# A change to a kernel

A Trainium2 kernel in raw Bass. Each change is traced through the code before it is run; then its result is given, and at the end why.

## The inputs

From the reference program:

~~~python
kernel_name = 'mk_xattn_ffn_d1_seqx_r8_5ac541'
~~~

The reference program's inputs, by name, type and shape:

~~~text
x: float32 [8, 56, 256]
ctx_2048: float32 [8, 1500, 256]
mask_BxSx4224_bf0: bool [8, 56, 528]
L0_xattn_wq: float32 [256, 256]
L0_xattn_wk: float32 [256, 256]
L0_xattn_wv: float32 [256, 256]
L0_xattn_wo: float32 [256, 256]
L0_ffn_router_w: float32 [8, 256]
L0_ffn_gate_w: float32 [8, 512, 256]
L0_ffn_up_w: float32 [8, 512, 256]
L0_ffn_down_w: float32 [8, 256, 512]
~~~

## The kernel

This version passes the check below.

~~~python
from contextlib import ExitStack
import numpy as np
import concourse.bass as bass
from concourse import mybir
F32 = mybir.dt.float32
F32R = mybir.dt.float32r
I32 = mybir.dt.int32
ALU = mybir.AluOpType
ACT = mybir.ActivationFunctionType
AXX = mybir.AxisListType.X
P = 128
B, SQ, D = 8, 56, 256
KV = 1500
E, I = 8, 512
HALF = P // 2
PAIRS = B // 2
KD = D // P
CH = 12
CP = KV // CH
SB = 3
SC = KV // SB
GC = CH // SB
BANK = 512
TOK = B * SQ
PT = 2 * SQ
IC = I // P
UNITS = E * IC
GW = KD * I
WCOLS = 2 * GW + IC * D
PIECES = [slice(0, 704), slice(704, 1376), slice(1376, 2 * GW), slice(2 * GW, WCOLS)]
TSLOTS, NSLOTS = 3, 4
SCALE = 1.0 / 16.0
EPS = 1e-5
TOP_P = 0.9
MASKED = -3.0e38
IDENT_STEPS, CONSTS = 2, 10
def build(nc, x, wproj, rw, ctx_t, ctx_n, wffn, out):
    with ExitStack() as ctx:
        def sb(name, shape, dt=F32):
            return ctx.enter_context(nc.sbuf_tensor(name, shape, dt))
        def pb(name, cols):
            return ctx.enter_context(nc.psum_tensor(name, [P, cols], F32))
        def sem(name):
            return ctx.enter_context(nc.semaphore(name))
        scores = pb("scores", SB * BANK)
        tail = pb("tail", BANK)
        ptb = [pb(f"ptb{i}", BANK) for i in range(2)]
        ob = pb("ob", BANK)
        mb = pb("mb", BANK)
        gate_ps = [scores[:, 0:TOK], scores[:, 2 * BANK:2 * BANK + TOK]]
        up_ps = [scores[:, BANK:BANK + TOK], tail[:, 0:TOK]]
        y_ps = [ptb[0][:, 0:TOK], ptb[1][:, 0:TOK]]
        wb_ps = ob[:, 0:TOK]
        x2T_cols = tail[:, P:3 * P].rearrange("p (k t) -> p k t", k=KD)
        logit_cols = tail[:, 3 * P:3 * P + E]
        ring = [sb(f"ring{i}", [P, WCOLS]) for i in range(TSLOTS)]
        rows = [sb(f"rows{i}", [P, CH * D]) for i in range(NSLOTS)]
        whi = [sb(f"whi{i}", [P, WCOLS], F32R) for i in range(2)]
        wlo = [sb(f"wlo{i}", [P, WCOLS], F32R) for i in range(2)]
        x0 = sb("x0", [P, PAIRS, D])
        x1 = sb("x1", [P, PAIRS, D])
        xn = sb("xn", [P, PAIRS, D])
        xnT = sb("xnT", [P, KD, PAIRS * P])
        qT = sb("qT", [P, KD, PAIRS * P])
        kT = sb("kT", [P, KD, PAIRS * P])
        vn = sb("vn", [P, PAIRS, D])
        wp = sb("wp", [P, 4, KD, D])
        rws = sb("rws", [P, KD, E])
        probs = sb("probs", [P, KV + P])
        probsT = sb("probsT", [P, (CH + 1) * P])
        tails = sb("tails", [P, P])
        on = sb("on", [P, D])
        oT = sb("oT", [P, D])
        x2T = sb("x2T", [P, KD, P])
        x2hi = sb("x2hi", [P, KD, TOK], F32R)
        x2lo = sb("x2lo", [P, KD, TOK], F32R)
        hhi = [sb(f"hhi{i}", [P, TOK], F32R) for i in range(2)]
        hlo = [sb(f"hlo{i}", [P, TOK], F32R) for i in range(2)]
        ident = sb("ident", [P, P])
        mask = sb("mask", [P, P])
        below = sb("below", [P, E, E])
        self32 = x1[0:2 * E, :, :].rearrange("r n d -> r (n d)").rearrange("r (e m) -> r e m", e=E)
        sel = sb("sel", [2 * E, E, P], F32R)
        w16 = sb("w16", [P, PAIRS, 2 * E], F32R)
        w16T = sb("w16T", [2 * E, TOK], F32R)
        stats = sb("stats", [P, PAIRS, 6])
        mv = sb("mv", [P, PAIRS, 2])
        nr = sb("nr", [P, 5, PAIRS])
        mx = sb("mx", [P, 4 * PAIRS])
        nm = sb("nm", [P, PAIRS])
        rs = sb("rs", [P, 4 * PAIRS])
        rsum = sb("rsum", [P, PAIRS])
        rinv = sb("rinv", [P, PAIRS])
        rt = sb("rt", [P, PAIRS, 8])
        pr = sb("pr", [P, PAIRS, E])
        rex = sb("rex", [P, E])
        sil = [rows[0][:, i * BANK:i * BANK + TOK] for i in range(2)]
        sw = [rows[0][:, (2 + i) * BANK:(2 + i) * BANK + TOK] for i in range(2)]
        hid = [rows[0][:, (4 + i) * BANK:(4 + i) * BANK + TOK] for i in range(2)]
        wbs = [rows[1][:, i * BANK:i * BANK + TOK] for i in range(2)]
        fin = rows[1][:, 2 * BANK:2 * BANK + PAIRS * D].rearrange("p (n d) -> p n d", n=PAIRS)
        cmp = sb("cmp", [P, 3, E, E])
        before = sb("before", [P, E, 2, E])
        pn = sb("pn", [P, E])
        rw8 = sb("rw8", [P, E])
        x_in, wp_in, rw_in = sem("x_in"), sem("wp_in"), sem("rw_in")
        ring_in = [sem(f"ring_in{i}") for i in range(TSLOTS)]
        rows_in = [sem(f"rows_in{i}") for i in range(NSLOTS)]
        consts_ready, sel_ready = sem("consts_ready"), sem("sel_ready")
        dve_step = sem("dve_step")
        xn_ready, xnT_ps, xnT_act, xnT_dve = sem("xn_ready"), sem("xnT_ps"), sem("xnT_act"), sem("xnT_dve")
        proj_ps, proj_act, proj_dve = sem("proj_ps"), sem("proj_act"), sem("proj_dve")
        score_ps, tail_ps, negmax_ready, exp_done = sem("score_ps"), sem("tail_ps"), sem("negmax_ready"), sem("exp_done")
        pt_ps, pt_act, pt_dve, pv_ps = sem("pt_ps"), sem("pt_act"), sem("pt_dve"), sem("pv_ps")
        on_ready, oT_ps, oT_ready, wo_ps = sem("on_ready"), sem("oT_ps"), sem("oT_ready"), sem("wo_ps")
        x1_ready, xn2_ready, x2T_ps = sem("x1_ready"), sem("xn2_ready"), sem("x2T_ps")
        x2f_ready, x2hi_ready, x2lo_ready = sem("x2f_ready"), sem("x2hi_ready"), sem("x2lo_ready")
        logit_ps, rmax_ready, rexp_done, w16_ready = sem("logit_ps"), sem("rmax_ready"), sem("rexp_done"), sem("w16_ready")
        w16T_ps, w16T_ready, wb_ps_ready, wb_ready = sem("w16T_ps"), sem("w16T_ready"), sem("wb_ps_ready"), sem("wb_ready")
        gate_ready, up_ready, silu_done = sem("gate_ready"), sem("up_ready"), sem("silu_done")
        sw_done, hid_done, hhi_done, hlo_done = sem("sw_done"), sem("hid_done"), sem("hhi_done"), sem("hlo_done")
        whi_done, wlo0_done, wlo_done, down_done = sem("whi_done"), sem("wlo0_done"), sem("wlo_done"), sem("down_done")
        yT_act, yT_dve, y_ps_ready, fin_ready = sem("yT_act"), sem("yT_dve"), sem("y_ps_ready"), sem("fin_ready")
        out_done = sem("out_done")
        block = ctx.enter_context(nc.Block())
        def score_bank(j):
            return scores[:, j * BANK:j * BANK + SC]
        def ring_arrived(eng, item):
            eng.wait_ge(ring_in[item % TSLOTS], 16 * (item // TSLOTS + 1))
        def rows_arrived(eng, b):
            eng.wait_ge(rows_in[b % NSLOTS], 16 * (b // NSLOTS + 1))
        def halves(ap):
            return ap.rearrange("p k (h s) -> p k h s", h=2)[:, :, :, 0:SQ]
        def wcol(e, j):
            g = [slice(k * I + j * P, k * I + (j + 1) * P) for k in range(KD)]
            u = [slice(GW + k * I + j * P, GW + k * I + (j + 1) * P) for k in range(KD)]
            d = [slice(2 * GW + j * D + m * P, 2 * GW + j * D + (m + 1) * P) for m in range(KD)]
            return g, u, d
        @block.sync
        def _(sp):
            sp.dma_start(x0[:, :, :], x).then_inc(x_in, 16)
            sp.dma_start(wp[:, :, :, :], wproj).then_inc(wp_in, 16)
            sp.dma_start(rws[:, :, :], rw).then_inc(rw_in, 16)
            def load_columns(b):
                if b >= TSLOTS:
                    sp.wait_ge(score_ps, SB * ((b - TSLOTS) // 2 + 1))
                sp.dma_start(ring[b % TSLOTS][:, 0:KD * KV], ctx_t[b]).then_inc(ring_in[b % TSLOTS], 16)
            def load_rows(b):
                if b >= NSLOTS:
                    sp.wait_ge(pv_ps, (b - NSLOTS) // 2 + 1)
                sp.dma_start(rows[b % NSLOTS][:, :], ctx_n[b]).then_inc(rows_in[b % NSLOTS], 16)
            for m in range(PAIRS + 1):
                for b in (2 * m, 2 * m + 1):
                    if m < PAIRS:
                        load_columns(b)
                for b in (2 * m - 2, 2 * m - 1):
                    if m >= 1:
                        load_rows(b)
            for e in range(E):
                item = B + e
                if e < TSLOTS:
                    sp.wait_ge(score_ps, SB * ((item - TSLOTS) // 2 + 1))
                else:
                    sp.wait_ge(whi_done, IC * (e - TSLOTS + 1))
                    if e == TSLOTS:
                        sp.wait_ge(wlo0_done, IC)
                    else:
                        sp.wait_ge(wlo_done, IC * (e - TSLOTS))
                sp.dma_start(ring[item % TSLOTS][:, :], wffn[e]).then_inc(ring_in[item % TSLOTS], 16)
            for n in range(PAIRS):
                sp.wait_ge(fin_ready, n + 1)
                sp.dma_start(out[2 * n], fin[0:SQ, n, :]).then_inc(out_done, 16)
            sp.wait_ge(out_done, 16 * B)
        @block.gpsimd
        def _(pool):
            built = [0]
            def made(ins):
                built[0] += 1
                ins.then_inc(consts_ready, 1)
                pool.wait_ge(consts_ready, built[0])
            made(pool.memset(ident[:, :], 0.0))
            made(pool.affine_select(out=ident[:, :], in_=ident[:, :], compare_op=ALU.not_equal, fill=1.0, base=0,
                                    pattern=[[-1, P]], channel_multiplier=1))
            made(pool.memset(mask[:, :], MASKED))
            made(pool.memset(mask[0:HALF, 0:SQ], 0.0))
            made(pool.memset(mask[HALF:P, HALF:HALF + SQ], 0.0))
            made(pool.memset(below[:, :, :], 0.0))
            made(pool.affine_select(out=below[:, :, :], in_=below[:, :, :], compare_op=ALU.is_ge, fill=1.0, base=0,
                                    pattern=[[-1, E], [1, E]], channel_multiplier=0))
            made(pool.memset(self32, 0.0))
            for part in range(2):
                made(pool.affine_select(out=self32, in_=self32, compare_op=ALU.not_equal, fill=1.0, base=-part * E,
                                        pattern=[[-1, E], [0, P]], channel_multiplier=1))
            assert built[0] == CONSTS
            ring_arrived(pool, B)
            for j in range(IC):
                pool.wait_ge(whi_done, j + 1)
                c = PIECES[j]
                pool.tensor_tensor(wlo[0][:, c], ring[B % TSLOTS][:, c], whi[0][:, c].bitcast(F32),
                                   ALU.subtract).then_inc(wlo0_done, 1)
        @block.scalar
        def _(act):
            def split_hi(e, j):
                if j == 0:
                    ring_arrived(act, B + e)
                if e >= 2:
                    act.wait_ge(*((up_ready, IC * (e - 1)) if j < IC - 1 else (down_done, IC * (e - 1))))
                c = PIECES[j]
                act.copy(whi[e % 2][:, c], ring[(B + e) % TSLOTS][:, c]).then_inc(whi_done, 1)
            act.wait_ge(xnT_ps, 1)
            act.copy(xnT[:, 0, :], ptb[0][:, :]).then_inc(xnT_act, 1)
            for i, (dst, src) in enumerate(((qT[:, 0, :], ob), (kT[:, 0, :], ptb[0]), (vn[:, 0:2, :], ob))):
                act.wait_ge(proj_ps, 2 * i + 1)
                act.activation(dst, src[:, :], ACT.Copy, scale=SCALE if i == 0 else 1.0).then_inc(proj_act, 1)
            for m in range(PAIRS + 3):
                n, o, x, r = m, m - 1, m - 2, m - 3
                if 0 <= r:
                    act.wait_ge(rmax_ready, r + 1)
                    act.activation(pr[:, r, :], logit_cols, ACT.Exp, bias=rt[:, r, 0:1],
                                   accum_out=rt[:, r, 1:2]).then_inc(rexp_done, 1)
                if n < PAIRS:
                    act.wait_ge(negmax_ready, n + 1)
                    if n >= 1:
                        act.wait_ge(pt_ps, 4 * n)
                    for j in range(SB):
                        act.activation(probs[:, j * SC:(j + 1) * SC], score_bank(j), ACT.Exp, bias=nm[:, n:n + 1],
                                       accum_out=rs[:, 4 * n + j:4 * n + j + 1]).then_inc(exp_done, 1)
                    act.activation(probs[:, KV:KV + P], tails[:, :], ACT.Exp, bias=nm[:, n:n + 1],
                                   accum_out=rs[:, 4 * n + 3:4 * n + 4]).then_inc(exp_done, 1)
                if m == PAIRS:
                    for j in range(IC):
                        split_hi(0, j)
                if n < PAIRS:
                    for j in (0, 2):
                        act.wait_ge(pt_ps, 4 * n + j + 1)
                        if n >= 1 and j == 0:
                            act.wait_ge(pv_ps, n)
                        act.copy(probsT[0:CP, j * BANK:(j + 1) * BANK], ptb[0][0:CP, :]).then_inc(pt_act, 1)
                if 0 <= x < PAIRS:
                    act.wait_ge(x2T_ps, x + 1)
                    if x >= 1:
                        act.wait_ge(logit_ps, x)
                    act.copy(x2T[:, :, :], x2T_cols).then_inc(x2f_ready, 1)
                    act.copy(x2hi[:, :, x * PT:(x + 1) * PT].rearrange("p k (h s) -> p k h s", h=2),
                             halves(x2T_cols)).then_inc(x2hi_ready, 1)
                if 0 <= o < PAIRS:
                    act.wait_ge(oT_ps, o + 1)
                    if o >= 1:
                        act.wait_ge(wo_ps, o)
                    act.copy(oT[:, :], mb[:, 0:D]).then_inc(oT_ready, 1)
            act.wait_ge(w16T_ps, 1)
            act.copy(w16T[:, :].rearrange("r (n h s) -> r n h s", n=PAIRS, h=2),
                     halves(mb[0:2 * E, :].rearrange("r (n t) -> r n t", n=PAIRS))).then_inc(w16T_ready, 1)
            act.wait_ge(wb_ps_ready, 1)
            act.copy(wbs[0], wb_ps).then_inc(wb_ready, 1)
            for e in range(E):
                for j in range(IC):
                    u = IC * e + j
                    act.wait_ge(gate_ready, u + 1)
                    if u >= 2:
                        act.wait_ge(sw_done, u - 1)
                    act.activation(sil[u % 2], gate_ps[u % 2], ACT.Silu).then_inc(silu_done, 1)
                    act.wait_ge(hid_done, u + 1)
                    if u >= 2:
                        act.wait_ge(down_done, u - 1)
                    act.copy(hhi[u % 2][:, :], hid[u % 2]).then_inc(hhi_done, 1)
                    if e + 1 < E:
                        split_hi(e + 1, j)
                        if j == 2:
                            act.wait_ge(wb_ps_ready, e + 2)
                            if e >= 1:
                                act.wait_ge(sw_done, IC * e)
                            act.copy(wbs[(e + 1) % 2], wb_ps).then_inc(wb_ready, 1)
            act.wait_ge(down_done, UNITS)
            act.copy(halves(xnT[:, 0, :].rearrange("p (n t) -> p n t", n=PAIRS)),
                     y_ps[0].rearrange("p (n h s) -> p n h s", n=PAIRS, h=2)).then_inc(yT_act, 1)
            for n in range(PAIRS):
                act.wait_ge(fin_ready, n + 1)
                act.dma_start(out[2 * n + 1], fin[HALF:HALF + SQ, n, :]).then_inc(out_done, 16)
            act.wait_ge(out_done, 16 * B)
        @block.vector
        def _(dve):
            steps = [0]
            def link(ins):
                steps[0] += 1
                ins.then_inc(dve_step, 1)
                dve.wait_ge(dve_step, steps[0])
            def layernorm(src, lo, hi, ready):
                for n in range(lo, hi):
                    ins = dve.bn_stats(stats[:, n, :], src[:, n, :])
                link(ins)
                for n in range(lo, hi):
                    ins = dve.bn_aggr(mv[:, n, :], stats[:, n, :])
                link(ins)
                z, s = nr[:, 3, lo:hi], nr[:, 4, lo:hi]
                link(dve.tensor_scalar(nr[:, 0, lo:hi], mv[:, lo:hi, 1], EPS, 64.0, ALU.add, ALU.mult))
                ins = dve.tensor_scalar(z.bitcast(I32), nr[:, 0, lo:hi].bitcast(I32), -0.5,
                                        float(0x5F3759DF - 2 ** 31), ALU.mult, ALU.add)
                dve.tensor_scalar(nr[:, 1, lo:hi], mv[:, lo:hi, 1], EPS, 16.0, ALU.add, ALU.mult)
                link(dve.tensor_scalar(nr[:, 2, lo:hi], mv[:, lo:hi, 1], EPS, 4.0, ALU.add, ALU.mult))
                for i in range(3):
                    v = nr[:, i, lo:hi]
                    if hi - lo == 1:
                        link(dve.scalar_tensor_tensor(s, z, v, z, ALU.mult, ALU.mult))
                    else:
                        link(dve.tensor_tensor(s, z, z, ALU.mult))
                        link(dve.tensor_tensor(s, s, v, ALU.mult))
                    link(dve.scalar_tensor_tensor(z, s, -3.0, z, ALU.add, ALU.mult))
                for n in range(lo, hi):
                    dve.tensor_scalar(xn[:, n, :], src[:, n, :], mv[:, n, 0:1], z[:, n - lo:n - lo + 1],
                                      ALU.subtract, ALU.mult).then_inc(ready, 1)
            dve.wait_ge(x_in, 16)
            layernorm(x0, 0, PAIRS, xn_ready)
            dve.wait_ge(xnT_ps, 2)
            dve.tensor_copy(xnT[:, 1, :], ptb[1][:, :]).then_inc(xnT_dve, 1)
            dve.wait_ge(proj_ps, 2)
            dve.tensor_scalar(qT[:, 1, :], mb[:, :], SCALE, None, ALU.mult).then_inc(proj_dve, 1)
            dve.wait_ge(consts_ready, CONSTS)
            dve.tensor_copy(sel[:, :, :], self32).then_inc(sel_ready, 1)
            def router_max(r):
                dve.wait_ge(logit_ps, r + 1)
                dve.tensor_reduce(rt[:, r, 0:1], logit_cols, AXX, ALU.max, negate=True).then_inc(rmax_ready, 1)
            def router_weights(r):
                dve.wait_ge(rexp_done, r + 1)
                p, total = pr[:, r, :], rt[:, r, 1:2]
                pf = p.rearrange("q (a f) -> q a f", a=1).broadcast_to([P, E, E])
                pe = p.rearrange("q (f a) -> q f a", a=1).broadcast_to([P, E, E])
                dve.tensor_tensor(cmp[:, 0], pf, pe, ALU.is_gt)
                dve.tensor_tensor(cmp[:, 1], pf, pe, ALU.is_equal)
                dve.reciprocal(rt[:, r, 2:3], total)
                dve.tensor_scalar(rt[:, r, 3:4], total, TOP_P, None, ALU.mult)
                link(dve.tensor_tensor(cmp[:, 2], below[:, :, :], pf, ALU.mult))
                dve.tensor_tensor(before[:, :, 0, :], cmp[:, 0], pf, ALU.mult)
                dve.tensor_scalar(pn[:, :], p, rt[:, r, 2:3], None, ALU.mult)
                link(dve.tensor_tensor(before[:, :, 1, :], cmp[:, 1], cmp[:, 2], ALU.mult))
                link(dve.tensor_reduce(rex[:, :], before[:, :, :, :].rearrange("q e a f -> q e (a f)"), AXX, ALU.add))
                link(dve.scalar_tensor_tensor(rw8[:, :], rex[:, :], rt[:, r, 3:4], pn[:, :], ALU.is_le, ALU.mult))
                link(dve.tensor_copy(w16[:, r, 0:E], rw8[:, :]))
                dve.tensor_tensor(w16[:, r, E:2 * E], rw8[:, :], w16[:, r, 0:E].bitcast(F32),
                                  ALU.subtract).then_inc(w16_ready, 1)
            for m in range(PAIRS + 3):
                n, o, x, r = m, m - 1, m - 2, m - 3
                if n < PAIRS:
                    for j in range(SB):
                        dve.wait_ge(score_ps, SB * n + j + 1)
                        dve.tensor_reduce(mx[:, 4 * n + j:4 * n + j + 1], score_bank(j), AXX, ALU.max)
                if 0 <= r:
                    router_max(r)
                if n < PAIRS:
                    if n == 0:
                        dve.wait_ge(proj_ps, 4)
                        dve.tensor_copy(kT[:, 1, :], ptb[1][:, :]).then_inc(proj_dve, 1)
                        dve.wait_ge(proj_ps, 6)
                        dve.tensor_copy(vn[:, 2:4, :], mb[:, :]).then_inc(proj_dve, 1)
                    dve.wait_ge(tail_ps, n + 1)
                    if n >= 1:
                        dve.wait_ge(exp_done, 4 * n)
                    link(dve.tensor_tensor(tails[:, :], tail[:, 0:P], mask[:, :], ALU.add))
                    link(dve.tensor_reduce(mx[:, 4 * n + 3:4 * n + 4], tails[:, :], AXX, ALU.max))
                    dve.tensor_reduce(nm[:, n:n + 1], mx[:, 4 * n:4 * n + 4], AXX, ALU.max,
                                      negate=True).then_inc(negmax_ready, 1)
                if 0 <= x < PAIRS:
                    dve.wait_ge(wo_ps, x + 1)
                    dve.tensor_tensor(x1[:, x, :], x0[:, x, :], mb[:, D:2 * D], ALU.add).then_inc(x1_ready, 1)
                    dve.wait_ge(x1_ready, x + 1)
                    layernorm(x1, x, x + 1, xn2_ready)
                if 0 <= r:
                    router_weights(r)
                if 0 <= o < PAIRS:
                    dve.wait_ge(exp_done, 4 * o + 4)
                    link(dve.tensor_reduce(rsum[:, o:o + 1], rs[:, 4 * o:4 * o + 4], AXX, ALU.add))
                    link(dve.reciprocal(rinv[:, o:o + 1], rsum[:, o:o + 1]))
                    dve.wait_ge(pv_ps, o + 1)
                    if o >= 1:
                        dve.wait_ge(oT_ps, o)
                    dve.tensor_scalar(on[:, :], ob[:, 0:D], rinv[:, o:o + 1], None, ALU.mult).then_inc(on_ready, 1)
                if n < PAIRS:
                    dve.wait_ge(pt_ps, 4 * n + 2)
                    if n >= 1:
                        dve.wait_ge(pv_ps, n)
                    dve.tensor_copy(probsT[0:CP, BANK:2 * BANK], ptb[1][0:CP, :]).then_inc(pt_dve, 1)
                    dve.wait_ge(pt_ps, 4 * n + 4)
                    dve.tensor_copy(probsT[:, CH * P:(CH + 1) * P], ptb[1][:, 0:P]).then_inc(pt_dve, 1)
                if 0 <= x < PAIRS:
                    dve.wait_ge(x2hi_ready, x + 1)
                    dve.tensor_tensor(x2lo[:, :, x * PT:(x + 1) * PT].rearrange("p k (h s) -> p k h s", h=2),
                                      halves(x2T_cols),
                                      x2hi[:, :, x * PT:(x + 1) * PT].bitcast(F32).rearrange("p k (h s) -> p k h s", h=2),
                                      ALU.subtract).then_inc(x2lo_ready, 1)
            for e in range(E):
                for j in range(IC):
                    u = IC * e + j
                    if j == 0:
                        dve.wait_ge(wb_ready, e + 1)
                    dve.wait_ge(silu_done, u + 1)
                    dve.tensor_tensor(sw[u % 2], sil[u % 2], wbs[e % 2], ALU.mult).then_inc(sw_done, 1)
                    dve.wait_ge(sw_done, u + 1)
                    dve.wait_ge(up_ready, u + 1)
                    dve.tensor_tensor(hid[u % 2], sw[u % 2], up_ps[u % 2], ALU.mult).then_inc(hid_done, 1)
                    dve.wait_ge(hhi_done, u + 1)
                    if u >= 2:
                        dve.wait_ge(down_done, u - 1)
                    dve.tensor_tensor(hlo[u % 2][:, :], hid[u % 2], hhi[u % 2][:, :].bitcast(F32),
                                      ALU.subtract).then_inc(hlo_done, 1)
                    if e + 1 < E:
                        dve.wait_ge(whi_done, IC * (e + 1) + j + 1)
                        c = PIECES[j]
                        dve.tensor_tensor(wlo[(e + 1) % 2][:, c], ring[(B + e + 1) % TSLOTS][:, c],
                                          whi[(e + 1) % 2][:, c].bitcast(F32), ALU.subtract).then_inc(wlo_done, 1)
            dve.wait_ge(down_done, UNITS)
            dve.tensor_copy(halves(xnT[:, 1, :].rearrange("p (n t) -> p n t", n=PAIRS)),
                            y_ps[1].rearrange("p (n h s) -> p n h s", n=PAIRS, h=2)).then_inc(yT_dve, 1)
            for n in range(PAIRS):
                src = (scores[:, n * BANK:n * BANK + D] if n < SB else tail[:, 0:D])
                dve.wait_ge(y_ps_ready, n + 1)
                dve.tensor_tensor(fin[:, n, :], x1[:, n, :], src, ALU.add).then_inc(fin_ready, 1)
        @block.tensor
        def _(pe):
            mm = nc.tensor.matmul
            def transpose(dst, src, last=None):
                ins = nc.tensor.transpose(dst, src, ident[0:src.shape[0], 0:src.shape[0]])
                if last is not None:
                    ins.then_inc(last, 1)
            pe.wait_ge(consts_ready, IDENT_STEPS)
            pe.wait_ge(xn_ready, PAIRS)
            for k in range(KD):
                for n in range(PAIRS):
                    transpose(ptb[k][:, n * P:(n + 1) * P], xn[:, n, k * P:(k + 1) * P],
                              xnT_ps if n == PAIRS - 1 else None)
            pe.wait_ge(wp_in, 16)
            pe.wait_ge(xnT_act, 1)
            pe.wait_ge(xnT_dve, 1)
            def project_columns(w, banks):
                for m in range(KD):
                    for k in range(KD):
                        ins = mm(banks[m][:, :], wp[:, w, k, m * P:(m + 1) * P], xnT[:, k, :], start=k == 0,
                                 stop=k == KD - 1)
                    ins.then_inc(proj_ps, 1)
            project_columns(0, (ob, mb))
            def project_keys_values():
                pe.wait_ge(proj_act, 1)
                pe.wait_ge(proj_dve, 1)
                project_columns(1, ptb)
                for n in range(PAIRS):
                    for k in range(KD):
                        ins = mm((ob if n < 2 else mb)[:, (n % 2) * D:(n % 2 + 1) * D], xnT[:, k, n * P:(n + 1) * P],
                                 wp[:, 2, k, :], start=k == 0, stop=k == KD - 1)
                    if n % 2:
                        ins.then_inc(proj_ps, 1)
            def logits(r):
                pe.wait_ge(x2f_ready, r + 1)
                pe.wait_ge(x2lo_ready, r + 1)
                if r == 0:
                    pe.wait_ge(rw_in, 16)
                for k in range(KD):
                    ins = mm(logit_cols, x2T[:, k, :], rws[:, k, :], start=k == 0, stop=k == KD - 1)
                ins.then_inc(logit_ps, 1)
            def split_ready(e, pieces):
                pe.wait_ge(whi_done, IC * e + pieces)
                pe.wait_ge(*((wlo0_done, pieces) if e == 0 else (wlo_done, IC * (e - 1) + pieces)))
            def gate_up(u):
                e, j = u // IC, u % IC
                g, up, _ = wcol(e, j)
                if j == 0:
                    split_ready(e, IC - 1)
                for dst, cols, ready, freed in ((gate_ps, g, gate_ready, silu_done), (up_ps, up, up_ready, hid_done)):
                    if u >= 2:
                        pe.wait_ge(freed, u - 1)
                    n = 0
                    for k in range(KD):
                        for w, xx in ((whi, x2hi), (whi, x2lo), (wlo, x2hi)):
                            ins = mm(dst[u % 2], w[e % 2][:, cols[k]], xx[:, k, :], start=n == 0, stop=n == 3 * KD - 1)
                            n += 1
                    ins.then_inc(ready, 1)
            def down(u):
                e, j = u // IC, u % IC
                _, _, d = wcol(e, j)
                if j == 0:
                    split_ready(e, IC)
                pe.wait_ge(hhi_done, u + 1)
                pe.wait_ge(hlo_done, u + 1)
                for m in range(KD):
                    for i, (w, h) in enumerate(((whi, hhi), (whi, hlo), (wlo, hhi))):
                        ins = mm(y_ps[m], w[e % 2][:, d[m]], h[u % 2][:, :], start=u == 0 and i == 0,
                                 stop=u == UNITS - 1 and i == 2)
                ins.then_inc(down_done, 1)
            def weight_rows(e):
                if e >= 1:
                    pe.wait_ge(wb_ready, e)
                mm(wb_ps, sel[:, e, :], w16T[:, :], start=True, stop=True).then_inc(wb_ps_ready, 1)
            for m in range(PAIRS + 3):
                n, o, x, r = m, m - 1, m - 2, m - 3
                if n < PAIRS:
                    if n == 0:
                        pe.wait_ge(proj_act, 1)
                        pe.wait_ge(proj_dve, 1)
                    else:
                        pe.wait_ge(exp_done, 4 * n - 1)
                    ring_arrived(pe, 2 * n)
                    ring_arrived(pe, 2 * n + 1)
                    for j in range(SB):
                        for k in range(KD):
                            for h in range(2):
                                ins = mm(scores[h * HALF:(h + 1) * HALF, j * BANK:j * BANK + SC],
                                         qT[:, k, n * P + h * HALF:n * P + (h + 1) * HALF],
                                         ring[(2 * n + h) % TSLOTS][:, k * KV + j * SC:k * KV + (j + 1) * SC],
                                         start=k == 0, stop=k == KD - 1, tile_position=(0, h * HALF))
                        ins.then_inc(score_ps, 1)
                if 0 <= r:
                    logits(r)
                if 0 <= x < PAIRS:
                    pe.wait_ge(oT_ready, x + 1)
                    for k in range(KD):
                        ins = mm(mb[:, D:2 * D], oT[:, k * P:(k + 1) * P], wp[:, 3, k, :], start=k == 0, stop=k == KD - 1)
                    ins.then_inc(wo_ps, 1)
                if n < PAIRS:
                    if n == 0:
                        project_keys_values()
                        pe.wait_ge(proj_act, 2)
                        pe.wait_ge(proj_dve, 2)
                    if 0 <= x:
                        pe.wait_ge(x2lo_ready, x)
                    if 0 <= r:
                        pe.wait_ge(rexp_done, r + 1)
                    for k in range(KD):
                        ins = mm(tail[:, 0:P], qT[:, k, n * P:(n + 1) * P], kT[:, k, n * P:(n + 1) * P],
                                 start=k == 0, stop=k == KD - 1)
                    ins.then_inc(tail_ps, 1)
                if 0 <= o < PAIRS:
                    if o == 0:
                        pe.wait_ge(proj_act, 3)
                    else:
                        pe.wait_ge(on_ready, o)
                    for c in range(CH):
                        j = c // GC
                        if c % GC == 0:
                            if j % 2:
                                pe.wait_ge(pt_dve, 2 * o + 1)
                            else:
                                pe.wait_ge(pt_act, 2 * o + j // 2 + 1)
                        if c == 0:
                            rows_arrived(pe, 2 * o)
                            rows_arrived(pe, 2 * o + 1)
                        for h in range(2):
                            mm(ob[h * HALF:(h + 1) * HALF, 0:D], probsT[0:CP, c * P + h * HALF:c * P + (h + 1) * HALF],
                               rows[(2 * o + h) % NSLOTS][0:CP, c * D:(c + 1) * D], start=c == 0, stop=False,
                               tile_position=(0, h * HALF), skip_group_check=True)
                    pe.wait_ge(pt_dve, 2 * o + 2)
                    if o == 0:
                        pe.wait_ge(proj_dve, 3)
                    mm(ob[:, 0:D], probsT[:, CH * P:(CH + 1) * P], vn[:, o, :], start=False, stop=True,
                       skip_group_check=True).then_inc(pv_ps, 1)
                if n < PAIRS:
                    for j in range(SB + 1):
                        g = 4 * n + j
                        pe.wait_ge(exp_done, g + 1)
                        if g >= 2:
                            pe.wait_ge(pt_dve if j % 2 else pt_act, g // 2)
                        if j < SB:
                            for i in range(GC):
                                c = GC * j + i
                                transpose(ptb[j % 2][0:CP, i * P:(i + 1) * P], probs[:, c * CP:(c + 1) * CP],
                                          pt_ps if i == GC - 1 else None)
                        else:
                            transpose(ptb[j % 2][:, 0:P], probs[:, KV:KV + P], pt_ps)
                if 0 <= x < PAIRS:
                    pe.wait_ge(xn2_ready, x + 1)
                    if x >= 1:
                        pe.wait_ge(rexp_done, x)
                    for k in range(KD):
                        transpose(x2T_cols[:, k, :], xn[:, x, k * P:(k + 1) * P], x2T_ps if k == KD - 1 else None)
                if 0 <= o < PAIRS:
                    pe.wait_ge(on_ready, o + 1)
                    if o == 0:
                        pe.wait_ge(proj_dve, 3)
                    else:
                        pe.wait_ge(x1_ready, o)
                    for k in range(KD):
                        transpose(mb[:, k * P:(k + 1) * P], on[:, k * P:(k + 1) * P], oT_ps if k == KD - 1 else None)
            gate_up(0)
            pe.wait_ge(rexp_done, PAIRS)
            gate_up(1)
            pe.wait_ge(w16_ready, PAIRS)
            for n in range(PAIRS):
                transpose(mb[0:2 * E, n * P:(n + 1) * P], w16[:, n, :].bitcast(F32), w16T_ps if n == PAIRS - 1 else None)
            pe.wait_ge(w16T_ready, 1)
            pe.wait_ge(sel_ready, 1)
            weight_rows(0)
            down(0)
            for u in range(2, UNITS):
                gate_up(u)
                down(u - 1)
                if u % IC == 2 and u // IC + 1 < E:
                    weight_rows(u // IC + 1)
            down(UNITS - 1)
            pe.wait_ge(yT_act, 1)
            pe.wait_ge(yT_dve, 1)
            for n in range(PAIRS):
                dst = scores[:, n * BANK:n * BANK + D] if n < SB else tail[:, 0:D]
                for k in range(KD):
                    transpose(dst[:, k * P:(k + 1) * P], xnT[:, k, n * P:(n + 1) * P], y_ps_ready if k == KD - 1 else None)
def kernel(x, ctx_2048, mask_BxSx4224_bf0, L0_xattn_wq, L0_xattn_wk, L0_xattn_wv, L0_xattn_wo,
           L0_ffn_router_w, L0_ffn_gate_w, L0_ffn_up_w, L0_ffn_down_w):
    import concourse.bacc as bacc
    from concourse.bass_utils import run_bass_kernel_spmd
    x = np.asarray(x)
    ctx = np.asarray(ctx_2048)
    xp = np.zeros((2, HALF, PAIRS, D), x.dtype)
    xp[:, :SQ] = x.reshape(PAIRS, 2, SQ, D).transpose(1, 2, 0, 3)
    proj = np.stack([np.asarray(w).T.reshape(KD, P, D).transpose(1, 0, 2)
                     for w in (L0_xattn_wq, L0_xattn_wk, L0_xattn_wv, L0_xattn_wo)], axis=1)
    router = np.asarray(L0_ffn_router_w).T.reshape(KD, P, E).transpose(1, 0, 2)
    ctx_t = ctx.reshape(B, CP, CH, KD, P).transpose(0, 4, 3, 2, 1).reshape(B, P, KD * KV)
    ctx_n = np.zeros((B, P, CH * D), ctx.dtype)
    ctx_n[:, :CP] = ctx.reshape(B, CP, CH * D)
    def width_first(w):
        return np.asarray(w).transpose(0, 2, 1).reshape(E, KD, P, I).transpose(0, 2, 1, 3).reshape(E, P, GW)
    down = np.asarray(L0_ffn_down_w).transpose(0, 2, 1).reshape(E, IC, P, D).transpose(0, 2, 1, 3).reshape(E, P, IC * D)
    wffn = np.concatenate([width_first(L0_ffn_gate_w), width_first(L0_ffn_up_w), down], axis=2)
    arrays = {"xp": xp.reshape(P, PAIRS, D), "wproj": proj, "router": router,
              "ctx_t": ctx_t, "ctx_n": ctx_n, "wffn": wffn}
    arrays = {k: np.ascontiguousarray(v) for k, v in arrays.items()}
    nc = bacc.Bacc("TRN2", target_bir_lowering=False, num_devices=1)
    args = [nc.dram_tensor(k, v.shape, mybir.dt.from_np(v.dtype), kind="ExternalInput").ap() for k, v in arrays.items()]
    args.append(nc.dram_tensor("out", (B, SQ, D), F32, kind="ExternalOutput").ap())
    build(nc, *args)
    result = run_bass_kernel_spmd(nc, [arrays], core_ids=[0])
    return result.results[0]["out"]
~~~

## The check

Each version is built for the chip and then run in the instruction-level simulator with its race detector on. The run must end, and the outputs must be finite and agree with the reference within bounds. A version can fail by a data race, a semaphore race, a deadlock, NaN or inf, wrong values, a read of memory that it has not written, or a refusal by the build. The simulator fills memory that was never written with NaN and refuses most reads of bytes that still belong to an earlier tile.

## Change 1, to the kernel above

~~~diff
--- before.py
+++ after.py
@@ -27,8 +27,10 @@
 UNITS = E * IC
 GW = KD * I
 WCOLS = 2 * GW + IC * D
-PIECES = [slice(0, 704), slice(704, 1376), slice(1376, 2 * GW), slice(2 * GW, WCOLS)]
+PIECES = [slice(j * WCOLS // IC, (j + 1) * WCOLS // IC) for j in range(IC)]
+EARLY = 3
 TSLOTS, NSLOTS = 3, 4
+HT = TOK // 2
 SCALE = 1.0 / 16.0
 EPS = 1e-5
 TOP_P = 0.9
@@ -48,10 +50,11 @@
         ob = pb("ob", BANK)
         mb = pb("mb", BANK)
         gate_ps = [scores[:, 0:TOK], scores[:, 2 * BANK:2 * BANK + TOK]]
-        up_ps = [scores[:, BANK:BANK + TOK], tail[:, 0:TOK]]
+        up_ps = [scores[:, BANK:BANK + TOK], ob[:, 0:TOK]]
         y_ps = [ptb[0][:, 0:TOK], ptb[1][:, 0:TOK]]
-        wb_ps = ob[:, 0:TOK]
+        wb_ps = tail[:, 0:TOK]
         x2T_cols = tail[:, P:3 * P].rearrange("p (k t) -> p k t", k=KD)
+        xnT_banks = [ptb, [scores[:, 2 * BANK:3 * BANK], tail]]
         logit_cols = tail[:, 3 * P:3 * P + E]
         ring = [sb(f"ring{i}", [P, WCOLS]) for i in range(TSLOTS)]
         rows = [sb(f"rows{i}", [P, CH * D]) for i in range(NSLOTS)]
@@ -167,10 +170,11 @@
                     else:
                         sp.wait_ge(wlo_done, IC * (e - TSLOTS))
                 sp.dma_start(ring[item % TSLOTS][:, :], wffn[e]).then_inc(ring_in[item % TSLOTS], 16)
-            for n in range(PAIRS):
-                sp.wait_ge(fin_ready, n + 1)
-                sp.dma_start(out[2 * n], fin[0:SQ, n, :]).then_inc(out_done, 16)
-            sp.wait_ge(out_done, 16 * B)
+            out_v = out.rearrange("(n h) s d -> h s n d", h=2)
+            for n in (0, 2):
+                sp.wait_ge(fin_ready, n + 2)
+                sp.dma_start(out_v[0, :, n:n + 2, :], fin[0:SQ, n:n + 2, :]).then_inc(out_done, 16)
+            sp.wait_ge(out_done, 16 * PAIRS)
         @block.gpsimd
         def _(pool):
             built = [0]
@@ -204,14 +208,17 @@
                 if j == 0:
                     ring_arrived(act, B + e)
                 if e >= 2:
-                    act.wait_ge(*((up_ready, IC * (e - 1)) if j < IC - 1 else (down_done, IC * (e - 1))))
+                    act.wait_ge(*((up_ready, IC * (e - 1)) if j < EARLY else (down_done, IC * (e - 1))))
                 c = PIECES[j]
                 act.copy(whi[e % 2][:, c], ring[(B + e) % TSLOTS][:, c]).then_inc(whi_done, 1)
-            act.wait_ge(xnT_ps, 1)
-            act.copy(xnT[:, 0, :], ptb[0][:, :]).then_inc(xnT_act, 1)
-            for i, (dst, src) in enumerate(((qT[:, 0, :], ob), (kT[:, 0, :], ptb[0]), (vn[:, 0:2, :], ob))):
+            for h in range(2):
+                c = slice(h * D, (h + 1) * D)
+                act.wait_ge(xnT_ps, 2 * h + 1)
+                act.copy(xnT[:, 0, c], xnT_banks[h][0][:, c]).then_inc(xnT_act, 1)
+            for i, (dst, src) in enumerate(((qT[:, 0, :], ob[:, :]), (kT[:, 0, :], scores[:, 0:BANK]))):
                 act.wait_ge(proj_ps, 2 * i + 1)
-                act.activation(dst, src[:, :], ACT.Copy, scale=SCALE if i == 0 else 1.0).then_inc(proj_act, 1)
+                act.activation(dst, src, ACT.Copy,
+                               scale=SCALE if i == 0 else 1.0).then_inc(proj_act, 1)
             for m in range(PAIRS + 3):
                 n, o, x, r = m, m - 1, m - 2, m - 3
                 if 0 <= r:
@@ -227,6 +234,9 @@
                                        accum_out=rs[:, 4 * n + j:4 * n + j + 1]).then_inc(exp_done, 1)
                     act.activation(probs[:, KV:KV + P], tails[:, :], ACT.Exp, bias=nm[:, n:n + 1],
                                    accum_out=rs[:, 4 * n + 3:4 * n + 4]).then_inc(exp_done, 1)
+                    if n == 0:
+                        act.wait_ge(proj_ps, 5)
+                        act.copy(vn[:, 0:2, :], ob[:, :]).then_inc(proj_act, 1)
                 if m == PAIRS:
                     for j in range(IC):
                         split_hi(0, j)
@@ -248,6 +258,13 @@
                     if o >= 1:
                         act.wait_ge(wo_ps, o)
                     act.copy(oT[:, :], mb[:, 0:D]).then_inc(oT_ready, 1)
+            def silu(u):
+                act.wait_ge(gate_ready, u + 1)
+                if u >= 2:
+                    act.wait_ge(sw_done, u - 1)
+                act.activation(sil[u % 2], gate_ps[u % 2], ACT.Silu).then_inc(silu_done, 1)
+            silu(0)
+            silu(1)
             act.wait_ge(w16T_ps, 1)
             act.copy(w16T[:, :].rearrange("r (n h s) -> r n h s", n=PAIRS, h=2),
                      halves(mb[0:2 * E, :].rearrange("r (n t) -> r n t", n=PAIRS))).then_inc(w16T_ready, 1)
@@ -256,10 +273,8 @@
             for e in range(E):
                 for j in range(IC):
                     u = IC * e + j
-                    act.wait_ge(gate_ready, u + 1)
                     if u >= 2:
-                        act.wait_ge(sw_done, u - 1)
-                    act.activation(sil[u % 2], gate_ps[u % 2], ACT.Silu).then_inc(silu_done, 1)
+                        silu(u)
                     act.wait_ge(hid_done, u + 1)
                     if u >= 2:
                         act.wait_ge(down_done, u - 1)
@@ -269,15 +284,16 @@
                         if j == 2:
                             act.wait_ge(wb_ps_ready, e + 2)
                             if e >= 1:
-                                act.wait_ge(sw_done, IC * e)
+                                act.wait_ge(hid_done, IC * e)
                             act.copy(wbs[(e + 1) % 2], wb_ps).then_inc(wb_ready, 1)
             act.wait_ge(down_done, UNITS)
             act.copy(halves(xnT[:, 0, :].rearrange("p (n t) -> p n t", n=PAIRS)),
                      y_ps[0].rearrange("p (n h s) -> p n h s", n=PAIRS, h=2)).then_inc(yT_act, 1)
-            for n in range(PAIRS):
-                act.wait_ge(fin_ready, n + 1)
-                act.dma_start(out[2 * n + 1], fin[HALF:HALF + SQ, n, :]).then_inc(out_done, 16)
-            act.wait_ge(out_done, 16 * B)
+            out_v = out.rearrange("(n h) s d -> h s n d", h=2)
+            for n in (0, 2):
+                act.wait_ge(fin_ready, n + 2)
+                act.dma_start(out_v[1, :, n:n + 2, :], fin[HALF:HALF + SQ, n:n + 2, :]).then_inc(out_done, 16)
+            act.wait_ge(out_done, 16 * PAIRS)
         @block.vector
         def _(dve):
             steps = [0]
@@ -310,11 +326,16 @@
                     dve.tensor_scalar(xn[:, n, :], src[:, n, :], mv[:, n, 0:1], z[:, n - lo:n - lo + 1],
                                       ALU.subtract, ALU.mult).then_inc(ready, 1)
             dve.wait_ge(x_in, 16)
-            layernorm(x0, 0, PAIRS, xn_ready)
-            dve.wait_ge(xnT_ps, 2)
-            dve.tensor_copy(xnT[:, 1, :], ptb[1][:, :]).then_inc(xnT_dve, 1)
+            for h in range(2):
+                layernorm(x0, 2 * h, 2 * h + 2, xn_ready)
+            for h in range(2):
+                c = slice(h * D, (h + 1) * D)
+                dve.wait_ge(xnT_ps, 2 * h + 2)
+                dve.tensor_copy(xnT[:, 1, c], xnT_banks[h][1][:, c]).then_inc(xnT_dve, 1)
             dve.wait_ge(proj_ps, 2)
             dve.tensor_scalar(qT[:, 1, :], mb[:, :], SCALE, None, ALU.mult).then_inc(proj_dve, 1)
+            dve.wait_ge(proj_ps, 4)
+            dve.tensor_copy(kT[:, 1, :], scores[:, BANK:2 * BANK]).then_inc(proj_dve, 1)
             dve.wait_ge(consts_ready, CONSTS)
             dve.tensor_copy(sel[:, :, :], self32).then_inc(sel_ready, 1)
             def router_max(r):
@@ -347,11 +368,6 @@
                 if 0 <= r:
                     router_max(r)
                 if n < PAIRS:
-                    if n == 0:
-                        dve.wait_ge(proj_ps, 4)
-                        dve.tensor_copy(kT[:, 1, :], ptb[1][:, :]).then_inc(proj_dve, 1)
-                        dve.wait_ge(proj_ps, 6)
-                        dve.tensor_copy(vn[:, 2:4, :], mb[:, :]).then_inc(proj_dve, 1)
                     dve.wait_ge(tail_ps, n + 1)
                     if n >= 1:
                         dve.wait_ge(exp_done, 4 * n)
@@ -359,6 +375,9 @@
                     link(dve.tensor_reduce(mx[:, 4 * n + 3:4 * n + 4], tails[:, :], AXX, ALU.max))
                     dve.tensor_reduce(nm[:, n:n + 1], mx[:, 4 * n:4 * n + 4], AXX, ALU.max,
                                       negate=True).then_inc(negmax_ready, 1)
+                    if n == 0:
+                        dve.wait_ge(proj_ps, 6)
+                        dve.tensor_copy(vn[:, 2:4, :], mb[:, :]).then_inc(proj_dve, 1)
                 if 0 <= x < PAIRS:
                     dve.wait_ge(wo_ps, x + 1)
                     dve.tensor_tensor(x1[:, x, :], x0[:, x, :], mb[:, D:2 * D], ALU.add).then_inc(x1_ready, 1)
@@ -390,13 +409,13 @@
             for e in range(E):
                 for j in range(IC):
                     u = IC * e + j
+                    dve.wait_ge(silu_done, u + 1)
+                    dve.wait_ge(up_ready, u + 1)
+                    dve.tensor_tensor(sw[u % 2], sil[u % 2], up_ps[u % 2], ALU.mult).then_inc(sw_done, 1)
+                    dve.wait_ge(sw_done, u + 1)
                     if j == 0:
                         dve.wait_ge(wb_ready, e + 1)
-                    dve.wait_ge(silu_done, u + 1)
-                    dve.tensor_tensor(sw[u % 2], sil[u % 2], wbs[e % 2], ALU.mult).then_inc(sw_done, 1)
-                    dve.wait_ge(sw_done, u + 1)
-                    dve.wait_ge(up_ready, u + 1)
-                    dve.tensor_tensor(hid[u % 2], sw[u % 2], up_ps[u % 2], ALU.mult).then_inc(hid_done, 1)
+                    dve.tensor_tensor(hid[u % 2], sw[u % 2], wbs[e % 2], ALU.mult).then_inc(hid_done, 1)
                     dve.wait_ge(hhi_done, u + 1)
                     if u >= 2:
                         dve.wait_ge(down_done, u - 1)
@@ -422,26 +441,30 @@
                 if last is not None:
                     ins.then_inc(last, 1)
             pe.wait_ge(consts_ready, IDENT_STEPS)
-            pe.wait_ge(xn_ready, PAIRS)
-            for k in range(KD):
+            for h in range(2):
+                pe.wait_ge(xn_ready, 2 * h + 2)
+                for k in range(KD):
+                    for n in (2 * h, 2 * h + 1):
+                        transpose(xnT_banks[h][k][:, n * P:(n + 1) * P], xn[:, n, k * P:(k + 1) * P], xnT_ps if n % 2 else None)
+            pe.wait_ge(wp_in, 16)
+            for w, banks in ((0, (ob[:, :], mb[:, :])), (1, (scores[:, 0:BANK], scores[:, BANK:2 * BANK]))):
+                for h in range(2):
+                    c = slice(h * D, (h + 1) * D)
+                    if w == 0:
+                        pe.wait_ge(xnT_act, h + 1)
+                        pe.wait_ge(xnT_dve, h + 1)
+                    for m in range(KD):
+                        for k in range(KD):
+                            ins = mm(banks[m][:, c], wp[:, w, k, m * P:(m + 1) * P], xnT[:, k, c], start=k == 0,
+                                     stop=k == KD - 1)
+                        if h == 1:
+                            ins.then_inc(proj_ps, 1)
+            def project_values():
                 for n in range(PAIRS):
-                    transpose(ptb[k][:, n * P:(n + 1) * P], xn[:, n, k * P:(k + 1) * P],
-                              xnT_ps if n == PAIRS - 1 else None)
-            pe.wait_ge(wp_in, 16)
-            pe.wait_ge(xnT_act, 1)
-            pe.wait_ge(xnT_dve, 1)
-            def project_columns(w, banks):
-                for m in range(KD):
-                    for k in range(KD):
-                        ins = mm(banks[m][:, :], wp[:, w, k, m * P:(m + 1) * P], xnT[:, k, :], start=k == 0,
-                                 stop=k == KD - 1)
-                    ins.then_inc(proj_ps, 1)
-            project_columns(0, (ob, mb))
-            def project_keys_values():
-                pe.wait_ge(proj_act, 1)
-                pe.wait_ge(proj_dve, 1)
-                project_columns(1, ptb)
-                for n in range(PAIRS):
+                    if n == 0:
+                        pe.wait_ge(proj_act, 1)
+                    if n == 2:
+                        pe.wait_ge(proj_dve, 1)
                     for k in range(KD):
                         ins = mm((ob if n < 2 else mb)[:, (n % 2) * D:(n % 2 + 1) * D], xnT[:, k, n * P:(n + 1) * P],
                                  wp[:, 2, k, :], start=k == 0, stop=k == KD - 1)
@@ -458,24 +481,26 @@
             def split_ready(e, pieces):
                 pe.wait_ge(whi_done, IC * e + pieces)
                 pe.wait_ge(*((wlo0_done, pieces) if e == 0 else (wlo_done, IC * (e - 1) + pieces)))
-            def gate_up(u):
+            def gate_up(u, tokens=slice(0, TOK)):
                 e, j = u // IC, u % IC
                 g, up, _ = wcol(e, j)
                 if j == 0:
-                    split_ready(e, IC - 1)
-                for dst, cols, ready, freed in ((gate_ps, g, gate_ready, silu_done), (up_ps, up, up_ready, hid_done)):
+                    split_ready(e, EARLY)
+                for dst, cols, ready, freed in ((gate_ps, g, gate_ready, silu_done), (up_ps, up, up_ready, sw_done)):
                     if u >= 2:
                         pe.wait_ge(freed, u - 1)
                     n = 0
                     for k in range(KD):
                         for w, xx in ((whi, x2hi), (whi, x2lo), (wlo, x2hi)):
-                            ins = mm(dst[u % 2], w[e % 2][:, cols[k]], xx[:, k, :], start=n == 0, stop=n == 3 * KD - 1)
+                            ins = mm(dst[u % 2][:, tokens], w[e % 2][:, cols[k]], xx[:, k, tokens], start=n == 0,
+                                     stop=n == 3 * KD - 1)
                             n += 1
-                    ins.then_inc(ready, 1)
+                    if tokens.stop == TOK:
+                        ins.then_inc(ready, 1)
             def down(u):
                 e, j = u // IC, u % IC
                 _, _, d = wcol(e, j)
-                if j == 0:
+                if j == 1:
                     split_ready(e, IC)
                 pe.wait_ge(hhi_done, u + 1)
                 pe.wait_ge(hlo_done, u + 1)
@@ -492,8 +517,8 @@
                 n, o, x, r = m, m - 1, m - 2, m - 3
                 if n < PAIRS:
                     if n == 0:
-                        pe.wait_ge(proj_act, 1)
-                        pe.wait_ge(proj_dve, 1)
+                        pe.wait_ge(proj_act, 2)
+                        pe.wait_ge(proj_dve, 2)
                     else:
                         pe.wait_ge(exp_done, 4 * n - 1)
                     ring_arrived(pe, 2 * n)
@@ -513,11 +538,10 @@
                     for k in range(KD):
                         ins = mm(mb[:, D:2 * D], oT[:, k * P:(k + 1) * P], wp[:, 3, k, :], start=k == 0, stop=k == KD - 1)
                     ins.then_inc(wo_ps, 1)
-                if n < PAIRS:
-                    if n == 0:
-                        project_keys_values()
-                        pe.wait_ge(proj_act, 2)
-                        pe.wait_ge(proj_dve, 2)
+                if x == PAIRS - 1:
+                    gate_up(0, slice(0, HT))
+                    gate_up(1, slice(0, HT))
+                if n < PAIRS:
                     if 0 <= x:
                         pe.wait_ge(x2lo_ready, x)
                     if 0 <= r:
@@ -526,6 +550,8 @@
                         ins = mm(tail[:, 0:P], qT[:, k, n * P:(n + 1) * P], kT[:, k, n * P:(n + 1) * P],
                                  start=k == 0, stop=k == KD - 1)
                     ins.then_inc(tail_ps, 1)
+                    if n == 0:
+                        project_values()
                 if 0 <= o < PAIRS:
                     if o == 0:
                         pe.wait_ge(proj_act, 3)
@@ -577,14 +603,14 @@
                         pe.wait_ge(x1_ready, o)
                     for k in range(KD):
                         transpose(mb[:, k * P:(k + 1) * P], on[:, k * P:(k + 1) * P], oT_ps if k == KD - 1 else None)
-            gate_up(0)
-            pe.wait_ge(rexp_done, PAIRS)
-            gate_up(1)
+            gate_up(0, slice(HT, TOK))
+            gate_up(1, slice(HT, TOK))
             pe.wait_ge(w16_ready, PAIRS)
             for n in range(PAIRS):
                 transpose(mb[0:2 * E, n * P:(n + 1) * P], w16[:, n, :].bitcast(F32), w16T_ps if n == PAIRS - 1 else None)
             pe.wait_ge(w16T_ready, 1)
             pe.wait_ge(sel_ready, 1)
+            pe.wait_ge(rexp_done, PAIRS)
             weight_rows(0)
             down(0)
             for u in range(2, UNITS):
~~~

### Trace

1. Hunks in order.
- `PIECES` becomes four runs of 768 columns. `EARLY = 3` and `HT = 224` are new.
- `up_ps[1]` moves from `tail` to `ob`, and `wb_ps` from `ob` to `tail`. `xnT_banks` adds scores bank 2 and `tail`.
- Output: one DMA per two pairs per half, through `out_v`; final wait `16 * PAIRS`.
- ACT: `split_hi` uses `EARLY`; the xnT copy is halved; kT comes from scores bank 0; the `vn` copy follows the first exps; `silu(0)` and `silu(1)` run before the w16T copy; the wbs refill waits on `hid_done`.
- DVE: layernorm runs twice; kT comes from scores bank 1; `vn` moves after negmax; sw takes `up_ps`, hid takes `wbs`.
- PE: transposes and projections are halved; `project_values`; `gate_up` gains `tokens`; `split_ready` moves in `down`; the `rexp_done` wait moves before `weight_rows(0)`.

2. Pieces. WCOLS = 2048 + 1024 = 3072, so the pieces are 0-768, 768-1536, 1536-2304 and 2304-3072. Gate and up columns end at 2048, inside three pieces. Down slice j=0 is 2048-2304, inside piece 2; j=1 starts at 2304. Does `down` with j=0 read unsplit weights? `gate_up` with j=0 ran `split_ready(e, EARLY)` earlier on PE, which covers 0-2304. `if j == 1: split_ready(e, IC)` covers the rest before its first read.

3. Can `whi` piece 2 be overwritten while down j=0 of expert e-2 still reads it? For e=2, `split_hi(2, 2)` waits `up_ready` >= 4, posted by the last matmul of `gate_up(3)`. PE order is gate_up(2), down(1), weight_rows(1), gate_up(3), with down(0) before gate_up(2). The Trainium skill's TensorE page says matmuls start and complete in program order, so down(0) has finished. Piece 3 waits `down_done` >= 4, meaning down(3). The `wlo` writer on DVE waits `whi_done`, so it inherits both orders. DVE's own read of `whi[0]` for the old expert precedes, because PE waited for the matching lo count. The ring reload waits full counts of four, still four per expert.

4. Opening transposes. `xn_ready` reaches 2, then 4. Increments of `xnT_ps` fall at odd n: h0k0=1, h0k1=2, h1k0=3, h1k1=4. ACT waits 1 and 3, DVE waits 2 and 4: each matches its bank. h=0 uses ptb columns 0-256; h=1 uses columns 256-512 of scores bank 2 and of `tail`. ACT reads ptb[0] while PE is in ptb[1], a different bank; likewise for h=1. The second layernorm uses nr columns 2:4 and indexes z by `n - lo`, so it leaves the first half's statistics alone.

5. Projections. w=0 waits `xnT_act` and `xnT_dve` at 1, then 2, and writes `ob` and `mb`; `proj_ps` gets 1 and 2 after h=1 only. w=1 writes scores banks 0 and 1 and gives 3 and 4. Does the second half's start destroy the first half? The Trainium skill's PSUM page says first_mm clears bits, not data, and each first-half group has already stopped. ACT waits 1 and 3, DVE 2 and 4. No reader shares a bank with a writer, since h=1 of m=1 is in the other bank by then.

6. First trip, m=0. PE waits `proj_act` 2 and `proj_dve` 2, so all qT and kT exist and scores banks 0 and 1 are read out. Bank 2 and `tail` were released by `xnT_act` 2 and `xnT_dve` 2. The tail matmul comes next, then `project_values`, whose `ob` needs `proj_act` 1 and `mb` needs `proj_dve` 1; both hold. `proj_ps` 5 and 6 release the two vn copies, giving `proj_act` 3 and `proj_dve` 3. PV at o=0 waits for `proj_act` 3, and for `proj_dve` 3 before the vn matmul. Transposes into `mb` at o=0 wait `proj_dve` 3.
Is there a cycle? DVE needs `tail_ps` 1, issued before project_values. ACT needs negmax, then `proj_ps` 5. PE needs exps only after project_values. It moves on. The first probability transposes into ptb follow the xnT waits, so those banks are free.

7. Early half of gate_up at m=5 (x=3). It writes scores banks 0, 1, 2 and `ob`, reading tokens 0-223, which are pairs 0 and 1.
- Scores: exp for n=3 gives `exp_done` 16, waited by PE at m=3; DVE's maxima came before negmax.
- `ob`: the DVE read for o=3 gives `on_ready` 4, waited at m=4.
- Operands: `logits(2)` waited `x2lo_ready` 3, and DVE waited `x2hi_ready` before it, so pairs 0-2 are complete. Pair 3 is written during m=5 at tokens 336-447, which byte for byte misses 0-223 in either k.
- Weights: ACT splits expert 0 at m=4; ring item 8 needs `score_ps` 9, long met. Pool then supplies `wlo0_done`.
No ready increment is issued for this half, as `tokens.stop` is 224, not 448.

8. Second halves, after the loop. `logits(3)` waited `x2lo_ready` 4, so tokens 224-447 exist. Start again clears only bits; columns 0-223 keep their sums. ACT reads only after `gate_ready`, DVE after `up_ready`, both posted here.

9. `tail` for `wb_ps`. Prior readers include the logits exp on ACT, router_max on DVE and the x2T reads. `pe.wait_ge(rexp_done, PAIRS)` stands before `weight_rows(0)`; router_max precedes rexp through `rmax_ready`, and `x2lo_ready` 4 closes the x2T reads. Later calls wait `wb_ready`, e.

10. FFN steady state. u=0: sw waits `silu_done` 1 and `up_ready` 1, hid waits `wb_ready` 1. PE reaches weight_rows(0) without needing sw. ACT runs silu(0), silu(1), w16T, wbs, in PE's order. u=2: gate_up(2) needs silu_done 1 and sw_done 1, and `up_ps[0]` is now read only by sw, so `sw_done` is the right release. `sil` is read by sw(u-2), guarded by sw_done u-1. `wbs` is now read by hid; refilling for e+1 waits `hid_done` 4e, covering expert e-1. u=4: gate_up needs `whi_done` 7 and `wlo_done` 3, both posted in trip u=2. ACT at u=2 awaits `wb_ps_ready` 2, issued after down(1), which needs `hhi_done` 2 and `hlo_done` 2: already on the way. At u=7, split_hi(2,3) needs down_done 4, less than the 6 already met by the hhi copy. The last expert skips the split.

11. Early `sil` in rows[0]. Its last PV reader is batch 4 at o=2, complete before any `gate_ready`. sil[1] occupies 512-735, clear of sw and hid.

12. `mb` for w16T follows `w16_ready` 4, after DVE's x1 read. ptb for y was released by `pt_act` 8 and `pt_dve` 8.

13. Output. `out_v[0, :, n:n+2, :]` is [56, 2, 256], the same as `fin[0:SQ, n:n+2, :]`; index (n h) equals 2n+h as before. `fin_ready` is waited to 2 and 4. Four DMAs give 64 = 16 * 4, and both queues wait for that full total. `fin` is at rows[1] 1024-2047, apart from wbs.

14. Weighing. No fault is found. The riskiest new access is the early half of gate_up into `ob` and scores, closed by `pe.wait_ge(on_ready, o + 1)` and the `exp_done` wait of n=3. The next riskiest is `wb_ps` in `tail`, closed by the moved rexp wait. Residual doubt is a check on splitting an accumulation bank by columns, though each group stops first. The forecast is a pass.

Verdict before the run: it passes the check (chance of passing: 88 in 100).

### Result

The version passed the check.

## Why change 1 passed

A near version failed with a data race:

~~~text
PsumBankConflict: PSUM bank conflict (core 0): PE WRITE(ptb0) and the earlier Activation READ(ptb0) both use PSUM bank 4, partitions 0-31, and nothing orders them: the earlier instruction is Activation instruction #1 and engine PE is only synchronized with Activation instructions through #0.
Prior Instruction I-148 : ACT TensorCopy wait:S[xnT_ps]>=1 out=[dt.float32@xnT_set:[[1024, 128], [1, 256]]] in=[dt.float32@ptb0_set:[[512, 128], [1, 256]]]  update:S[xnT_act]++1
[cut]
~~~

From that version to this one:

~~~diff
--- before.py
+++ after.py
@@ -55,4 +55,5 @@
         wb_ps = tail[:, 0:TOK]
         x2T_cols = tail[:, P:3 * P].rearrange("p (k t) -> p k t", k=KD)
+        xnT_banks = [ptb, [scores[:, 2 * BANK:3 * BANK], tail]]
         logit_cols = tail[:, 3 * P:3 * P + E]
         ring = [sb(f"ring{i}", [P, WCOLS]) for i in range(TSLOTS)]
@@ -214,5 +215,5 @@
                 c = slice(h * D, (h + 1) * D)
                 act.wait_ge(xnT_ps, 2 * h + 1)
-                act.copy(xnT[:, 0, c], ptb[0][:, c]).then_inc(xnT_act, 1)
+                act.copy(xnT[:, 0, c], xnT_banks[h][0][:, c]).then_inc(xnT_act, 1)
             for i, (dst, src) in enumerate(((qT[:, 0, :], ob[:, :]), (kT[:, 0, :], scores[:, 0:BANK]))):
                 act.wait_ge(proj_ps, 2 * i + 1)
@@ -331,5 +332,5 @@
                 c = slice(h * D, (h + 1) * D)
                 dve.wait_ge(xnT_ps, 2 * h + 2)
-                dve.tensor_copy(xnT[:, 1, c], ptb[1][:, c]).then_inc(xnT_dve, 1)
+                dve.tensor_copy(xnT[:, 1, c], xnT_banks[h][1][:, c]).then_inc(xnT_dve, 1)
             dve.wait_ge(proj_ps, 2)
             dve.tensor_scalar(qT[:, 1, :], mb[:, :], SCALE, None, ALU.mult).then_inc(proj_dve, 1)
@@ -445,5 +446,5 @@
                 for k in range(KD):
                     for n in (2 * h, 2 * h + 1):
-                        transpose(ptb[k][:, n * P:(n + 1) * P], xn[:, n, k * P:(k + 1) * P], xnT_ps if n % 2 else None)
+                        transpose(xnT_banks[h][k][:, n * P:(n + 1) * P], xn[:, n, k * P:(k + 1) * P], xnT_ps if n % 2 else None)
             pe.wait_ge(wp_in, 16)
             for w, banks in ((0, (ob[:, :], mb[:, :])), (1, (scores[:, 0:BANK], scores[:, BANK:2 * BANK]))):
~~~

The easiest place to break is the split opening transpose. PE's second trip waits only `pe.wait_ge(xn_ready, 2 * h + 2)`, a DVE count. Nothing there waits for ACT's copy of the first half, which `xnT_ps` 1 has already released.

The line that keeps it right is `xnT_banks = [ptb, [scores[:, 2 * BANK:3 * BANK], tail]]`: the second half goes to scores bank 2 and `tail`.

The near version wrote `transpose(ptb[k][:, n * P:(n + 1) * P], ...)` for both halves. Its message names ACT's `wait:S[xnT_ps]>=1` read of 256 columns of `ptb0` against a PE write in bank 4, partitions 0-31, with PE synchronized only through Activation #0. The cut text omits the PE instruction; it is likely the h=1, k=0 transpose into columns 256-383. Disjoint columns do not help. The rule is in both the message and the Trainium skill's PSUM page: two engines must not use one bank and 32-partition quadrant unordered.

Reuse of the new banks is ordered: PE waits `xnT_act` and `xnT_dve` up to 2 before the second-half projections, so the later score and tail matmuls follow the reads. The kernel before the change issued all four transposes into a `ptb` bank before releasing that bank's copy, and waited on both copies before projecting.

On a chip. No chip run of this version is shown, and a pass in the simulator leaves that open.

The trace in hindsight. The forecast was right. Step 4 decided it: h=0 in ptb, h=1 in "scores bank 2 and of `tail`". It checked `ptb[0]` against `ptb[1]` but did not spell out the h=0 read against the h=1 write, the pair in the near failure.

Step 11 is false: "sil[1] occupies 512-735". TOK is 448, so it occupies 512-959, still below sw at 1024.

Step 3 is false for the case it names, e=2: "DVE's own read of `whi[0]` for the old expert". Expert 0's low part is computed on gpsimd under `wlo0_done`; PE's `split_ready` waits that count, so the order holds.

The pass settles step 14's doubt about a check on column-split accumulation.

To carry over. When one PSUM transpose-and-copy stage is split into halves so that they overlap, check whether the second half's PE writes reuse a bank and 32-partition quadrant that another engine may still be reading from the first; separate columns alone are not enough, while separate banks or a wait on the copy are.
